# A change to a kernel

A Trainium2 kernel in raw Bass. Each change is traced through the code before it is run; then its result is given, and at the end why.

## The inputs

From the reference program:

~~~python
kernel_name = 'mk_vit_tower_d2_tok_img1024_r4_329e6b'
~~~

The reference program's inputs, by name, type and shape:

~~~text
x: float32 [32, 3, 96, 96]
L0_tok_ln1_g: float32 [768]
L0_tok_ln1_b: float32 [768]
L0_tok_W_proj: float32 [768, 256]
L0_tok_b_proj: float32 [256]
L0_tok_ln2_g: float32 [256]
L0_tok_ln2_b: float32 [256]
L0_tok_cls_token: float32 [1, 1, 256]
L0_tok_pos_emb: float32 [1, 37, 256]
L0_attn_W_Q: float32 [256, 256]
L0_attn_W_K: float32 [256, 256]
L0_attn_W_V: float32 [256, 256]
L0_attn_W_O: float32 [256, 256]
L0_attn_q_ln_w: float32 [16]
L0_attn_q_ln_b: float32 [16]
L0_attn_k_ln_w: float32 [16]
L0_attn_k_ln_b: float32 [16]
L0_attn_sparse_W_V: float32 [16, 16, 128]
L0_attn_sparse_W_O: float32 [16, 128, 16]
L0_ffn_gate_w: float32 [256, 8]
L0_ffn_w1: float32 [8, 256, 1024]
L0_ffn_b1: float32 [8, 1024]
L0_ffn_w2: float32 [8, 1024, 256]
L0_ffn_b2: float32 [8, 256]
L1_attn_W_DQ: float32 [256, 32]
L1_attn_b_DQ: float32 [32]
L1_attn_W_UQ: float32 [32, 1024]
L1_attn_b_UQ: float32 [1024]
L1_attn_W_DKV: float32 [256, 32]
L1_attn_b_DKV: float32 [32]
L1_attn_W_UK: float32 [32, 1024]
L1_attn_b_UK: float32 [1024]
L1_attn_W_UV: float32 [32, 1024]
L1_attn_b_UV: float32 [1024]
L1_attn_W_QR: float32 [32, 256]
L1_attn_b_QR: float32 [256]
L1_attn_W_KR: float32 [256, 32]
L1_attn_b_KR: float32 [32]
L1_attn_W_O: float32 [1024, 256]
L1_attn_b_O: float32 [256]
L1_ffn_router_w: float32 [16, 256]
L1_ffn_gate_up_proj: float32 [16, 256, 512]
L1_ffn_down_proj: float32 [16, 256, 256]
L1_ffn_shared_gate_w: float32 [1024, 256]
L1_ffn_shared_up_w: float32 [1024, 256]
L1_ffn_shared_down_w: float32 [256, 1024]
~~~

## The kernel

This version passes the check below. Parts that the changes do not touch are left out, as marked.

~~~python
import concourse.bass as bass
from concourse import mybir
from contextlib import ExitStack
F32 = mybir.dt.float32
BF16 = mybir.dt.bfloat16
I32 = mybir.dt.int32
U32 = mybir.dt.uint32
ALU = mybir.AluOpType
ACT = mybir.ActivationFunctionType
AX = mybir.AxisListType
P = 128
B, C, HW, PS = 32, 3, 96, 16
G = HW // PS
ED = 256
KC = ED // P
# ... lines 16 to 18 left out
S = NP + 1
TOK = B * S
NT = 10
# ... lines 22 to 26 left out
E0, FF0, NT0 = 8, 1024, 17
# ... lines 28 to 31 left out
class Chain:
    def __init__(self, engine, sem, per=None):
        self.engine, self.sem, self.per, self.base, self.n = engine, sem, per, 0, 0
    def at(self, i):
        assert self.n in (0, self.per), (self.n, self.per)
        self.base, self.n = i * self.per, 0
    def did(self, ins):
        ins.then_inc(self.sem, 1)
        self.n += 1
    def wait(self):
        self.engine.wait_ge(self.sem, self.base + self.n)
# ... lines 43 to 59 left out
def vit_tower(nc, a, out):
    ctx = ExitStack()
    with ctx:
        def sb(name, shape, dt=F32):
            return ctx.enter_context(nc.sbuf_tensor(name, shape, dt))[:]
        def sem(name):
            return ctx.enter_context(nc.semaphore(name))
# ... lines 67 to 72 left out
        xn = sb("xn", [P, NT, ED])
        xT = sb("xT", [P, KC, NT * P])
# ... lines 75 to 79 left out
        before = sb("before", [P, P], BF16)
# ... lines 81 to 84 left out
        eps_col = sb("eps_col", [P, 1])
        stats = sb("stats", [P, NT, 3, 6])
        meanvar = sb("meanvar", [P, NT, 2])
        sd = sb("sd", [P, NT])
        rstd = sb("rstd", [P, NT])
# ... lines 90 to 94 left out
        weight = sb("weight", [P, NT])
# ... lines 96 to 110 left out
        b2 = sb("b2", [E0, ED])
# ... lines 112 to 191 left out
        onehotT = moe.take(NT, P)
# ... lines 193 to 199 left out
        lat_k = at1.take(B * S)
        keys = at1.take(H1 // 2, B * S)
# ... lines 202 to 219 left out
        psum = ctx.enter_context(nc.psum_tensor("psum", [P, 8 * 512], F32))
        def bank(b, n=1):
            return psum[:, 512 * b:512 * (b + n)]
# ... lines 223 to 243 left out
        loads["pos"] = [(h[32 * j:32 * j + 32, t:t + nt, :], pos[:, n:n + nt, :].broadcast_to((32, nt, ED)))
                        for t, nt, j, n in token_runs()]
        cls_pos = xn[0:32, NT - 1, :]
# ... lines 247 to 257 left out
        loads["small"] += [(gate_w0, rows("L0_ffn_gate_w")), (router1, a["L1_ffn_router_w"]), (b2, a["L0_ffn_b2"])]
# ... lines 259 to 272 left out
        w1v = w1.rearrange("p (e k f) -> p e k f", e=E0, k=KC)
        w2v = w2.rearrange("p (e c n) -> p e c n", e=E0, n=ED)
        W1 = a["L0_ffn_w1"].rearrange("e (k p) f -> p e k f", p=P)
        W2 = a["L0_ffn_w2"].rearrange("e (c p) n -> p e c n", p=P)
        loads["w1"] = [(w1v[:, e], W1[:, e]) for e in range(E0)]
        loads["w2"] = [(w2v[:, e], W2[:, e]) for e in range(E0)]
# ... lines 279 to 286 left out
        load_sem = {name: sem(f"ld_{name}") for name in loads}
        def arrived(engine, name, n=None):
            engine.wait_ge(load_sem[name], 16 * (len(loads[name]) if n is None else n))
        (prep_zeroed, consts_ready, averages_ready, prep_mm, prep_out, tiled_ready, folded, ln1_stats, ln1_sd,
         patch_ready, patch_mm, patchT_ready, z_mm, z_taken, ln2_stats, ln2_sd, pos_ready, embedded,
# ... lines 292 to 298 stand in the diff
         s1_mm, s1_taken, p1_exp, p1_sum, p1_norm, t1_mm, pT1_ready, c1_mm, c1_taken, o1_mm, bias_added,
         w_mm, w_ready, shg_mm, shu_mm, silu_ready, sT_ready, sho_mm, sho_taken, stored, xscaled) = [sem(n) for n in """
         prep_zeroed consts_ready averages_ready prep_mm prep_out tiled_ready folded ln1_stats ln1_sd
         patch_ready patch_mm patchT_ready z_mm z_taken ln2_stats ln2_sd pos_ready embedded
# ... lines 303 to 309 stand in the diff
         s1_mm s1_taken p1_exp p1_sum p1_norm t1_mm pT1_ready c1_mm c1_taken o1_mm bias_added
         w_mm w_ready shg_mm shu_mm silu_ready sT_ready sho_mm sho_taken stored xscaled""".split()]
        rows_loaded = [[sem(f"rows_loaded{l}{s}") for s in range(2)] for l in range(2)]
        rows_mm = [sem(f"rows_mm{l}") for l in range(2)]
        rowsT_ready = [sem(f"rowsT_ready{l}") for l in range(2)]
        hid_mm = [sem(f"hid_mm{l}") for l in range(2)]
        hid_ready = [sem(f"hid_ready{l}") for l in range(2)]
        hidT_mm = [sem(f"hidT_mm{l}") for l in range(2)]
        hidT_ready = [sem(f"hidT_ready{l}") for l in range(2)]
        y_mm = [sem(f"y_mm{l}") for l in range(2)]
        y_ready = [sem(f"y_ready{l}") for l in range(2)]
        y_stored = [[sem(f"y_stored{l}{s}") for s in range(2)] for l in range(2)]
        experts_done = sem("experts_done")
        spread, reshuffled, tile_order = sem("spread"), sem("reshuffled"), sem("tile_order")
        def to_tiles(c):
            y = yT[:, c, :].rearrange("p (n b) -> p n b", b=B)
            o = ctxT[:, c, :].rearrange("p (n b) -> p n b", b=B)
            yield (o[:, 0:4 * G, :].rearrange("p (t j) b -> p t j b", j=4),
                   y[:, 1:1 + 4 * G, :].rearrange("p (j t) b -> p t j b", j=4))
            late_o = o[:, 4 * G:6 * G, :].rearrange("p (u w r) b -> p w u r b", w=2, r=2)
            late_y = y[:, 1 + 4 * G:1 + 6 * G, :].rearrange("p (r w u) b -> p w u r b", r=2, w=2)
# ... lines 331 to 336 stand in the diff
        SCALE0, SCALE1 = HD0 ** -0.5, (DK + DC) ** -0.5
        PREP = ["q", "k", "v", "mix", "woT", "uk0", "uk1", "uq", "woe", "uv", "keyT", "router", "b1", "valO",
                "bias_o"]
        MIX = PREP.index("mix")
# ... lines 341 to 346 stand in the diff
        @block.sync
        def _(sp):
            def load(name, part=slice(None)):
                with nc.allow_non_contiguous_dma(reason="columns of a few vectors"):
                    for dst, src in loads[name][part]:
                        sp.dma_start(dst, src).then_inc(load_sem[name], 16)
# ... lines 353 to 355 left out
            sp.wait_ge(prep_zeroed, 1)
# ... lines 357 to 361 left out
            for l in range(2):
                zx = sorted_x[l].rearrange("(n p) e -> p n e", p=P)
                for n in range(0, nt_of[l], 8):
                    m = min(8, nt_of[l] - n)
                    sp.dma_start(zx[:, n:n + m, :], zero[:, 0:m * ED].rearrange("p (n e) -> p n e", e=ED))\
                      .then_inc(zero_stored, 16)
            sp.wait_ge(zero_stored, 16 * 7)
            sp.wait_ge(embedded, 1)
            load("w1", slice(0, E0 - 1))
            sp.wait_ge(qk_norm, len(QK))
            load("w2", slice(0, E0 // 2))
            sp.wait_ge(c_taken, PAIRS)
            for hd in range(H0):
                r = HD0 * (hd % 8)
                sp.dma_start(shuffled.rearrange("d (q h) b -> h d q b", h=H0)[hd],
                             ctxT[r:r + HD0, hd // 8, :].rearrange("p (q b) -> p q b", b=B)).then_inc(spread, 16)
            sp.wait_ge(spread, 16 * H0)
            for hd in range(H0):
                r = HD0 * (hd % 8)
                sp.dma_start(yT[r:r + HD0, hd // 8, :], shuffled[:, S * hd:S * hd + S, :]
                             .rearrange("d q b -> d (q b)")).then_inc(reshuffled, 16)
            sp.wait_ge(o_mm, NT)
            load("w1", slice(E0 - 1, E0))
            load("w2", slice(E0 // 2, E0))
            def experts(l):
                xs = sorted_x[l].rearrange("(t p) e -> p t e", p=P)
                def front(i, s, k):
                    sp.wait_ge(rows_mm[l], i)
                    sp.dma_start(rows_in[:, s:s + 1, :], xs[:, bass.ds(i, 1), :]).then_inc(rows_loaded[l][s], 16)
                sp.wait_ge(scattered, 16 * NT * (l + 1))
# ... lines 392 to 398 stand in the diff
            load("shared", slice(0, 2))
# ... lines 400 to 410 stand in the diff
        def _(pool):
            ch = Chain(pool, sem("pool_chain"))
            def zeroed(*views):
                for v in views:
# ... lines 415 to 418 left out
            for v, at in ((bias_u, DC), (bias_u, 64 + DC), (bias_k, 2 * DC)):
                ch.did(pool.affine_select(out=v[:], in_=v[:], pattern=[[0, 1]], compare_op=ALU.not_equal,
                                          fill=1.0, base=-at, channel_multiplier=1))
                ch.wait()
            pool.memset(ones_row[:], 1.0).then_inc(prep_zeroed, 1)
            def select(v, pattern, op, fill, base, mult):
                ch.did(pool.affine_select(out=v, in_=v, pattern=pattern, compare_op=op, fill=fill, base=base,
                                          channel_multiplier=mult))
# ... lines 427 to 432 left out
            ch.did(pool.memset(eps_col[:], EPS))
# ... lines 434 to 439 left out
            ch.did(pool.iota(iota_e[:], pattern=[[1, 34]], base=0, channel_multiplier=0,
                             allow_small_or_imprecise_dtypes=True))
            ch.did(pool.iota(thresholds[:], pattern=[[P, NT]], base=0, channel_multiplier=0,
# ... lines 443 to 448 left out
            pool.tensor_tensor(out=hp, in0=hp, in1=ln2_b.rearrange("p (o e) -> p o e", o=1)
                               .broadcast_to((P, NCUT, ED)), op=ALU.add).then_inc(pos_ready, 1)
            arrived(pool, "cls")
            pool.tensor_tensor(out=h[0:32, NT - 1, :], in0=h[0:32, NT - 1, :], in1=cls_pos, op=ALU.add)\
# ... lines 453 to 462 left out
            ln_tok = xT.rearrange("p k (n b) -> p k b n", b=B)
            def front(i, s, k):
                pool.wait_ge(v_mm, i)
                for k in range(KC):
                    ins = pool.tensor_copy(xv[:, s, k, :].rearrange("p (j n) -> p j n", j=2)[:, :, 0:S],
                                           ln_tok[:, k, bass.ds(i * 2, 2), 0:S])
                    ins.then_inc(xv_ready, 1)
                pool.wait_ge(s_mm, i)
                for c in range(KC):
                    pool.tensor_tensor(
# ... lines 473 to 476 left out
                        op=ALU.mult).then_inc(k_ready, 1)
            def back(i, s, k):
                pool.wait_ge(p_sum, i + 1)
                pv = p_ring[:, s, :, 0:S]
                pool.tensor_tensor(out=pv, in0=pv, in1=sm[:, s, :].rearrange("p (g o) -> p g o", o=1)
                                   .broadcast_to((P, 16, S)), op=ALU.mult).then_inc(p_norm, 1)
            pipelined(pool, PAIRS, (front, 0), (back, 1))
            def scatter(l):
                pool.wait_ge(slots_ready, l + 1)
                pool.wait_ge(zero_stored, 16 * 7)
                for t in range(NT):
                    n = P if t < NT - 1 else B
                    pool.indirect_dma_start(
                        out=sorted_x[l], out_offset=bass.IndirectOffsetOnAxis(
                            ap=slot[0:n, l, t:t + 1].bitcast(U32), axis=0),
                        in_=xn[0:n, t, :], in_offset=None).then_inc(scattered, 16)
            def store_rows(l):
                ys = sorted_y[l].rearrange("(t p) e -> p t e", p=P)
                def store(i, s, k):
                    pool.wait_ge(y_ready[l], i + 1)
                    pool.dma_start(ys[:, bass.ds(i, 1), :], rows_out[:, s:s + 1, :]).then_inc(y_stored[l][s], 16)
                pipelined(pool, nt_of[l], (store, 0))
            def gather(l):
                for s in range(2):
                    pool.wait_ge(y_stored[l][s], 16 * ((nt_of[l] + 1 - s) // 2))
                pool.wait_ge(scattered, 16 * NT * (l + 1))
                for t in range(NT):
                    n = P if t < NT - 1 else B
# ... lines 505 to 511 stand in the diff
            pool.wait_ge(y_mm[0], NT0 + 1)
            pool.wait_ge(bias2_mm, NT)
            for v in (lat_u, lat_v, u_ring, lk_ring, p1_ring, ctx1T):
                ch.did(pool.memset(v, 0.0))
# ... lines 516 to 525 left out
            def back1(i, s, k):
# ... lines 527 to 529 left out
                pool.tensor_tensor(out=pv, in0=pv, in1=sm1[:, s, :].rearrange("p (g o) -> p g o", o=1)
                                   .broadcast_to((P, 8, S)), op=ALU.mult).then_inc(p1_norm, 1)
# ... lines 532 to 536 left out
        def _(act):
            def evacuated(sems, dst, src, **kw):
                ins = act.activation(dst, src, ACT.Copy)
                ins.then_inc(sems, 1)
            act.wait_ge(prep_mm, 1)
            evacuated(prep_out, bias_z, bank(6)[:, 0:ED])
            def ln1_deviation(n, t0, t1):
                act.wait_ge(ln1_stats, n + 1)
                act.activation(sd[:, t0:t1], meanvar[:, t0:t1, 1], ACT.Sqrt, bias=eps_col[:, 0:1])\
                   .then_inc(ln1_sd, 1)
            ln1_deviation(0, 0, G)
            for t in range(NCUT):
                act.wait_ge(patch_mm, t + 1)
                if t >= 2:
                    act.wait_ge(z_mm, t - 1)
                act.activation(patchT[:, t % 2].rearrange("p c n -> p (c n)"),
                               bank(2 * (t % 2), 2)[:, 0:PD], ACT.Copy).then_inc(patchT_ready, 1)
                if t == G - 1:
                    ln1_deviation(1, G, NCUT)
# ... lines 556 to 568 stand in the diff
                    continue
                act.wait_ge(prep_mm, n + 2)
                src = pb(n)
                two = lambda v: v.rearrange("p k e -> p (k e)")
                if what in ("q", "k", "v", "woT", "woe"):
                    dst = {"q": qT, "k": kT, "v": vT, "woT": woT, "woe": woe}[what]
                    evacuated(prep_out, two(dst), src)
                elif what == "router":
                    evacuated(prep_out, two(routerT1[:]), src[:, 0:KC * E1])
                elif what == "b1":
                    evacuated(prep_out, two(b1T[:]), src[:, 0:E0 * FF0 // P])
                elif what in ("uk0", "uk1"):
                    m = 4 * (what == "uk1")
                    evacuated(prep_out, two(ukT[:, m:m + 4, :]), src)
                elif what in ("uq", "uv"):
                    evacuated(prep_out, two(uqT if what == "uq" else uvT), src[:, 0:H1 * (DC + 1)])
                elif what == "keyT":
                    evacuated(prep_out, keyT[:].rearrange("p a (r n) -> p (a r) n", r=2)[:, :, 0:DC + 1],
                              src[:, 0:H1 * (DC + 1)].rearrange("p (g n) -> p g n", g=H1))
                elif what == "valO":
                    evacuated(prep_out, two(valO[:]), src)
                elif what == "bias_o":
                    evacuated(prep_out, bias_o[:], src[:, 0:ED])
            layernorm(0)
            def sd_of(v):
                n = BLOCKS[QK[v][2]][1]
                act.wait_ge(var_mm, v + 1)
                act.activation(sq[:, v % QKR, 0:n], bank(QKR + v % QKR)[:, 0:n], ACT.Sqrt, bias=eps_col[:, 0:1])\
                   .then_inc(sd_ready, 1)
            def key_affine(v):
# ... lines 599 to 601 left out
                part = kn[:, c].rearrange("p b n -> p n b")[:, c0 // B:(c0 + n) // B, :]
                act.activation(part, part, ACT.Identity, scale=k_w[:, 0:1], bias=k_b[:, 0:1]).then_inc(khead_ready, 1)
            for v, (_, _, blk) in enumerate(QK):
# ... lines 605 to 608 left out
                act.activation(raw[:, v % QKR, 0:n], bank(v % QKR)[:, 0:n], ACT.Copy).then_inc(sq_ready, 1)
# ... lines 610 to 619 left out
            def queries(i, s, k):
                act.wait_ge(s_mm, i)
                for half in range(2):
                    r = slice(64 * half, 64 * half + 64)
                    act.activation(q_ring[r, s, :, :, QP * half:QP * half + S],
                                   qn[r, :, bass.ds(i * 2, 2), :], ACT.Identity,
                                   scale=q_w[r, 0:1], bias=q_b[r, 0:1]).then_inc(q_ready, 1)
            def values(i, s, k):
                act.wait_ge(v_mm, i + 2)
                act.wait_ge(c_mm, i)
                for half in range(2):
                    for j in range(2):
                        cols = lambda v: v.rearrange("p (g two d) -> p g two d", two=2, d=HD0)[:, :, half, :]
                        act.activation(cols(v_ring[64 * half:64 * half + 64, s, j, :]),
                                       cols(bank(6)[64 * j:64 * j + 64, 0:ED]), ACT.Copy).then_inc(v_ready, 1)
# ... lines 635 to 638 left out
            def back(i, s, k):
                act.wait_ge(t_mm, i + 2)
                act.wait_ge(c_mm, i)
                act.activation(pT[s], bank(4, 2).rearrange("p (g n) -> p g n", n=QP)[:, :, 0:S], ACT.Copy)\
# ... lines 643 to 645 left out
            for dst, src in to_tiles(0):
                act.activation(dst, src, ACT.Copy).then_inc(tile_order, 1)
            layernorm(1)
            act.wait_ge(top_ready, 1)
            act.activation(logits[:, :, 0:E0], logits[:, :, 0:E0], ACT.Exp).then_inc(gate_ready, 1)
            for n in range(3):
                act.wait_ge(ohT_mm, n + 1)
                m = min(4, NT - 4 * n)
                act.activation(onehotT[0:E0, 4 * n:4 * n + m, :].rearrange("p t n -> p (t n)"),
                               bank(5 + n)[0:E0, 0:P * m], ACT.Copy).then_inc(ohT_ready, 1)
            act.wait_ge(slots_ready, 1)
            def xfront(i, s, k):
                act.wait_ge(rows_mm[0], i + 2)
                act.activation(rowsT[:, s], bank(0)[:, 0:KC * P].rearrange("p (k n) -> p k n", k=KC), ACT.Copy)\
                   .then_inc(rowsT_ready[0], 1)
            def xback(i, s, k):
# ... lines 662 to 665 left out
                for c in range(FF0 // P):
                    act.activation(hidT[:, s, c, :], bank(4, 2)[:, P * c:P * c + P], ACT.Gelu,
                                   bias=b1f[:, bass.ds(e * (FF0 // P) + c, 1)]).then_inc(hidT_ready[0], 1)
# ... lines 669 to 672 left out
            for which in range(2):
                for c0, n in BLOCKS:
# ... lines 675 to 679 left out
                    act.activation(dst, bank(v % 2)[:, 0:n].rearrange("p (n b) -> p n b", b=B), ACT.Identity,
                                   bias=(bias_k if which else bias_u)[:, 0:1]).then_inc(lat_ready, 1)
                    v += 1
            for v in range(12):
                c0, n = BLOCKS[v % 3]
                act.wait_ge(keys_mm, v + 1)
                act.activation(keys[:, v // 3, c0:c0 + n], bank(2 + v % 2)[:, 0:n], ACT.Copy).then_inc(keys_ready, 1)
            def queries1(i, s, k):
                act.wait_ge(s1_mm, i)
                for half in range(2):
                    r = slice(64 * half, 64 * half + 64)
                    act.activation(u_ring[r, s, :, QP * half:QP * half + QP],
                                   lat_u[r, bass.ds(i * 2, 2), :], ACT.Copy).then_inc(u_ready, 1)
            def values1(i, s, k):
                act.wait_ge(lv_mm, i + 2)
                act.wait_ge(c1_mm, i)
                for half in range(2):
                    for j in range(2):
                        act.activation(lat_v[64 * half:64 * half + 64, s, j, DC * half:DC * half + DC],
                                       bank(6)[64 * j:64 * j + 64, 0:DC], ACT.Copy).then_inc(lv_ready, 1)
# ... lines 700 to 711 left out
            act.activation(weight[:], top[:], ACT.Sigmoid).then_inc(gate_ready, 1)
            for v in range(12):
# ... lines 714 to 718 left out
                act.activation(dst, bank(v % 2), ACT.Copy).then_inc(w_ready, 1)
# ... lines 720 to 734 left out
            def xback1(i, s, k):
                act.wait_ge(hidT_mm[1], i + 2)
                act.wait_ge(y_mm[1], i)
                act.activation(hidT[:, s, 0:2, :].rearrange("p c n -> p (c n)"), bank(4)[:, 0:2 * P], ACT.Copy)\
# ... lines 739 to 741 left out
        def _(dve):
            ch = Chain(dve, sem("dve_chain"))
# ... lines 744 to 751 left out
            ch.did(dve.tensor_scalar(average[:], blk, 1.0 / HD0, None, ALU.mult))
            ch.wait()
            dve.tensor_tensor(out=centre[:], in0=ident[:], in1=average[:], op=ALU.subtract).then_inc(averages_ready, 1)
            def patch_of(t):
                return x_a[:, :, :, PS * t:PS * t + PS] if t < G else x_b[:, :, :, PS * (t - G):PS * (t - G) + PS]
            def ln1(t0, t1):
                for t in range(t0, t1):
                    for c in range(C):
                        ch.did(dve.bn_stats(stats[:, t, c, :], patch_of(t)[:, c]))
                ch.wait()
                for t in range(t0, t1):
                    last = dve.bn_aggr(meanvar[:, t, :], stats[:, t, :, :].rearrange("p c s -> p (c s)"))
# ... lines 764 to 767 left out
            for c in range(PC):
                last = dve.tensor_scalar(wg_proj[:, c, :], w_proj[:, c, :], ln1_g[:, c:c + 1], None, ALU.mult)
            last.then_inc(folded, 1)
            dve.wait_ge(ln1_sd, 1)
            ch.did(dve.reciprocal(rstd[:, 0:G], sd[:, 0:G]))
            ch.wait()
            def norm1(t):
                if t >= 2:
                    dve.wait_ge(patch_mm, t - 1)
                dve.tensor_scalar(patch[:, t % 2].rearrange("p (c i w) -> p c i w", c=C, i=PS), patch_of(t),
                                  meanvar[:, t, 0:1], rstd[:, t:t + 1], ALU.subtract, ALU.mult).then_inc(patch_ready, 1)
            def take_z(t):
# ... lines 780 to 782 left out
                dve.tensor_tensor(out=xn[:, t, :], in0=bank(4 + t % 2)[:, 0:ED], in1=bias_z, op=ALU.add)\
                   .then_inc(z_taken, 1)
            norm1(0)
            for t in range(1, NCUT):
                if t == G:
# ... lines 788 to 790 left out
                    ch.did(dve.reciprocal(rstd[:, G:NCUT], sd[:, G:NCUT]))
# ... lines 792 to 796 left out
            for t in range(NCUT):
                ch.did(dve.bn_stats(stats[:, t, 0, :], xn[:, t, :]))
            ch.wait()
            for t in range(NCUT):
                last = dve.bn_aggr(meanvar[:, t, :], stats[:, t, 0, :])
            last.then_inc(ln2_stats, 1)
            arrived(dve, "attn0")
            ch.did(dve.tensor_reduce(sv_w[0:H0, :], sparse_v[0:H0], axis=AX.X, op=ALU.add))
            ch.did(dve.tensor_reduce(so_w[0:H0, :], sparse_o[0:H0].rearrange("p k d -> p d k"), axis=AX.X, op=ALU.add))
            ch.wait()
            for dst, src in ((tiled_v, sv_w), (tiled_o, so_w)):
                last = dve.tensor_copy(dst[0:H0, :].rearrange("p (r d) -> p r d", d=HD0), over(src[0:H0, :], 8))
            last.then_inc(tiled_ready, 1)
            dve.wait_ge(ln2_sd, 1)
            ch.did(dve.reciprocal(rstd[:, 0:NCUT], sd[:, 0:NCUT]))
            ch.wait()
            for t in range(NCUT):
                ch.did(dve.tensor_scalar(xn[:, t, :], xn[:, t, :], meanvar[:, t, 0:1], rstd[:, t:t + 1],
                                         ALU.subtract, ALU.mult))
            ch.wait()
            dve.wait_ge(prep_mm, 1 + PREP.index("mix") + 1)
            dve.scalar_tensor_tensor(out=blockM, in0=bank(7 - PREP.index("mix") % 2)[:, 0:P], scalar=1.0 / (P * P),
                                     in1=blk, op0=ALU.mult, op1=ALU.mult).then_inc(mixed, 1)
            dve.wait_ge(pos_ready, 2)
            for t in range(NCUT):
                ch.did(dve.tensor_tensor(out=xn[:, t, :], in0=xn[:, t, :], in1=ln2_g, op=ALU.mult))
            ch.wait()
            for t in range(NCUT):
                last = dve.tensor_tensor(out=h[:, t, :], in0=h[:, t, :], in1=xn[:, t, :], op=ALU.add)
                ch.did(last)
            ch.wait()
            dve.sem_inc(embedded, 1)
# ... lines 829 to 847 stand in the diff
                dve.wait_ge(sd_ready, v + 1)
                ch.did(dve.reciprocal(sq[:, v % QKR, 0:n], sq[:, v % QKR, 0:n]))
                ch.wait()
                dst = (kn if which else qn)[:, c].rearrange("p b n -> p n b")[:, c0 // B:(c0 + n) // B, :]
                if v == 0:
                    dve.wait_ge(embedded, 1)
                r3 = raw[:, v % QKR, 0:n].rearrange("p (n b) -> p n b", b=B)
                s3 = sq[:, v % QKR, 0:n].rearrange("p (n b) -> p n b", b=B)
                if which:
                    dve.tensor_tensor(out=dst, in0=r3, in1=s3, op=ALU.mult).then_inc(qk_norm, 1)
# ... lines 858 to 860 left out
                n0 = c0 // B
                for t in range(n0 // 4, (n0 + n // B) // 4):
# ... lines 863 to 869 left out
                if n0 + n // B == S:
                    parts.append((seq[:, 0:1, :], S - 1 - n0, 1))
                for q, (d, q0, m) in enumerate(parts):
                    ins = dve.tensor_tensor(out=d, in0=r3[:, q0:q0 + m, :], in1=s3[:, q0:q0 + m, :], op=ALU.mult)
                ins.then_inc(qk_norm, 1)
            chf = Chain(dve, sem("dve_chain_max0"), 1)
            chs = Chain(dve, sem("dve_chain_sum0"), 1)
            dve.wait_ge(at0_zeroed, 1)
            def fmax(i, s, k):
# ... lines 879 to 885 left out
                dve.tensor_tensor(out=p_ring[:, s, :, 0:S].rearrange("p (j g) n -> p j g n", j=2), in0=sc,
                                  in1=mx[:, s, :].rearrange("p (j g o) -> p j g o", j=2, o=1)
                                  .broadcast_to((P, 2, 8, S)), op=ALU.subtract).then_inc(s_taken, 1)
            def fctx(i, s, k):
                dve.wait_ge(c_mm, i + 2)
                dve.tensor_copy(ctxT.rearrange("p c (n b) -> p c b n", b=B)[:, :, bass.ds(i * 2, 2), :],
                                bank(7)[:, 0:4 * S].rearrange("p (c j n) -> p c j n", c=2, j=2)).then_inc(c_taken, 1)
            def fsum(i, s, k):
                chs.at(i)
                dve.wait_ge(p_exp, i + 1)
                chs.did(dve.tensor_reduce(sm[:, s, :], p_ring[:, s, :, 0:S], axis=AX.X, op=ALU.add))
# ... lines 897 to 915 stand in the diff
                dve.wait_ge(logits_mm, l + 1)
                ch.did(dve.tensor_copy(lg, bank(4)[:, 0:NT * E].rearrange("p (t e) -> p t e", e=E)))
                ch.wait()
                ch.did(dve.tensor_reduce(top[:], lg, axis=AX.X, op=ALU.max))
# ... lines 920 to 924 left out
                if l == 0:
                    dve.tensor_tensor(out=lg, in0=lg, in1=wide(top[:], E), op=ALU.subtract).then_inc(top_ready, 1)
                ch.did(dve.scalar_tensor_tensor(out=mk, in0=mk, scalar=-64.0, in1=over(iota_e[:, 0:E], NT),
                                                op0=ALU.mult, op1=ALU.add))
# ... lines 929 to 941 left out
                if l == 0:
                    ch.did(dve.tensor_reduce(weight[:], lg, axis=AX.X, op=ALU.add))
                    ch.wait()
                    ch.did(dve.reciprocal(weight[:], weight[:]))
                else:
                    for t in range(NT):
                        ch.did(dve.tensor_scalar(xn[:, t, :], xn[:, t, :], weight[:, t:t + 1], None, ALU.mult))
# ... lines 949 to 955 left out
                ch.did(dve.tensor_reduce(tl, over_e, axis=AX.X, op=ALU.add))
                ch.wait()
                ch.did(dve.tensor_tensor(out=base_tmp[:, 0:E, 0:E], in0=lower_e[:, 0:E, 0:E], in1=over(tl, E),
                                         op=ALU.mult))
                ch.wait()
                ch.did(dve.tensor_reduce(bs, base_tmp[:, 0:E, 0:E], axis=AX.X, op=ALU.add))
                ch.wait()
                ch.did(dve.tensor_tensor(out=en, in0=bs, in1=tl, op=ALU.add))
                ch.did(dve.scalar_tensor_tensor(out=mk, in0=over(bs, NT), scalar=float(P), in1=rank,
                                                op0=ALU.mult, op1=ALU.add))
                ch.wait()
                ch.did(dve.tensor_tensor(out=mk, in0=mk, in1=oh, op=ALU.mult))
                ch.did(dve.tensor_tensor(out=tile_cmp[0:1, 0:nt, 0:E - 1], in0=wide(iota_e[0:1, 0:nt], E - 1),
                                         in1=over(end_e[0:1, 0:E - 1], nt), op=ALU.is_ge))
                ch.wait()
                ch.did(dve.tensor_reduce(slot_f[:], mk, axis=AX.X, op=ALU.add))
                ch.did(dve.tensor_reduce(tile_e_f[0:1, 0:nt], tile_cmp[0:1, 0:nt, 0:E - 1], axis=AX.X, op=ALU.add))
                ch.wait()
                ch.did(dve.tensor_copy(slot[:, l, :], slot_f[:]))
                ch.did(dve.tensor_copy(tile_e[0:1, l, 0:nt], tile_e_f[0:1, 0:nt]))
# ... lines 976 to 978 left out
            def take_hid0(i, s, k):
                dve.wait_ge(hidT_mm[0], i)
                for half in range(2):
                    dve.wait_ge(hid_mm[0], i * 2 + half + 1)
                    dve.tensor_copy(hid[:, s, 512 * half:512 * half + 512], bank(2 + half)).then_inc(hid_ready[0], 1)
            def take_y(l):
                def body(i, s, k):
                    dve.wait_ge(y_mm[l], i + 2)
                    dve.wait_ge(y_stored[l][s], k * 16)
# ... lines 988 to 1002 stand in the diff
            chf1 = Chain(dve, sem("dve_chain_max1"), 1)
            chs1 = Chain(dve, sem("dve_chain_sum1"), 1)
            dve.wait_ge(at1_zeroed, 1)
            def fmax1(i, s, k):
# ... lines 1007 to 1012 left out
                dve.tensor_tensor(out=p1_ring[:, s, :, 0:S], in0=sc, in1=wide(mx1[:, s, :], S),
                                  op=ALU.subtract).then_inc(s1_taken, 1)
            def fctx1(i, s, k):
                dve.wait_ge(c1_mm, i + 2)
                for j in range(2):
                    ins = dve.tensor_copy(
                        ctx1T.rearrange("p r (n b) -> p r b n", b=B)[:, :, bass.ds(i * 2 + j, 1), 0:S]
                        .rearrange("p r o n -> p r (o n)"),
                        bank(7)[:, 2 * S * j:2 * S * j + 2 * S].rearrange("p (r n) -> p r n", r=2))
                    ins.then_inc(c1_taken, 1)
            def fsum1(i, s, k):
                chs1.at(i)
                dve.wait_ge(p1_exp, i + 1)
                chs1.did(dve.tensor_reduce(sm1[:, s, :], p1_ring[:, s, :, 0:S], axis=AX.X, op=ALU.add))
# ... lines 1027 to 1034 stand in the diff
            v = 0
            for bl, (c0, n) in enumerate(BLOCKS):
                for f in range(SF // P):
                    dve.wait_ge(silu_ready, v + 1)
                    dve.wait_ge(shu_mm, v + 1)
                    if bl and f == 0:
                        dve.wait_ge(sho_mm, t_done)
                    dve.tensor_tensor(out=sT[:, f, 0:n], in0=bank(2 + v % 2)[:, 0:n], in1=sg[:, v % 2, 0:n],
                                      op=ALU.mult).then_inc(sT_ready, 1)
                    v += 1
                for t in range(c0 // P, (c0 + n + P - 1) // P):
                    m = min(P, TOK - t * P)
                    dve.wait_ge(sho_mm, t + 1)
                    dve.tensor_tensor(out=h[0:m, t, :], in0=h[0:m, t, :], in1=bank(4 + t % 4)[0:m, 0:ED], op=ALU.add)\
                       .then_inc(sho_taken, 1)
                    t_done = t + 1
            def take_hid1(i, s, k):
                dve.wait_ge(hidT_mm[1], i)
                dve.wait_ge(silu1, i + 1)
# ... lines 1054 to 1065 stand in the diff
                for n, (l, r) in enumerate(terms):
                    last = pe.matmul(dst, l, r, start=n == 0, stop=n == len(terms) - 1)
                return last
            for ahead in (v_mm, s_mm, c_mm, t_mm, lv_mm, s1_mm, c1_mm, t1_mm, *rows_mm, *hidT_mm, *y_mm):
                pe.sem_inc(ahead, 1)
# ... lines 1071 to 1073 left out
            product(bank(6)[:, 0:ED], [(ln1_b[:, c:c + 1].broadcast_to((P, P)), w_proj[:, c, :]) for c in range(PC)]
                    + [(ones_row[0:1, :], b_proj[0:1, :])]).then_inc(prep_mm, 1)
            pe.wait_ge(folded, 1)
            for t in range(NCUT + 1):
# ... lines 1078 to 1085 left out
                if t:
# ... lines 1087 to 1090 left out
                    product(bank(4 + u % 2)[:, 0:ED], [(patchT[:, u % 2, c, :], wg_proj[:, c, :]) for c in range(PC)])\
# ... lines 1092 to 1096 left out
            def turned(dst, src, ident_n=P):
                return pe.transpose(dst, src, ident[0:ident_n, 0:ident_n])
            for n, what in enumerate(PREP):
# ... lines 1100 to 1118 left out
                elif what == "b1":
                    last = turned(b[:, 0:E0 * FF0 // P], b1_rows[:], E0 * FF0 // P)
# ... lines 1121 to 1135 left out
                elif what == "valO":
                    for hd in range(H1):
                        r, half = 32 * (hd // 2), hd % 2
                        last = pe.matmul(b[r:r + 32, ED * half:ED * half + ED], uvT[:, hd, 0:DC], wo1_raw[:, hd, :],
                                         start=True, stop=True)
                elif what == "bias_o":
                    last = product(b[:, 0:ED], [(uvT[:, hd, DC:DC + 1].broadcast_to((P, P)), wo1_raw[:, hd, :])
# ... lines 1143 to 1151 left out
            def layernorm(n):
                for t in range(NT):
                    pe.wait_ge(xn_ready, NT * n + t + 1)
                    if t >= 4:
                        pe.wait_ge(xT_ready, NT * n + t - 3)
                    for k in range(KC):
                        last = turned(bank(t % 4)[:, P * k:P * k + P], xn[:, t, P * k:P * k + P])
                    last.then_inc(xT_mm, 1)
                pe.wait_ge(xT_ready, NT * (n + 1))
            layernorm(0)
            pe.wait_ge(prep_out, prep_done(len(PREP) - 1))
            for v in range(len(QK) + 1):
                if v < len(QK):
# ... lines 1165 to 1169 left out
                    product(bank(v % QKR)[:, 0:n], [(w[:, k, P * c:P * c + P], xT[:, k, c0:c0 + n]) for k in range(KC)])\
# ... lines 1171 to 1180 left out
            def scores0(i, s, k):
                pe.wait_ge(xv_ready, i * 2 + 2)
                pe.wait_ge(v_ready, i * 4)
                product(bank(6)[:, 0:ED], [(xv[:, s, c, :], vT[:, c, :]) for c in range(KC)]).then_inc(v_mm, 1)
# ... lines 1185 to 1199 left out
            def context0(i, s, k):
                pe.wait_ge(pT_ready, i + 1)
                pe.wait_ge(v_ready, i * 4 + 4)
                pe.wait_ge(c_taken, i)
                for g in range(8):
                    j, c, pair = g // 4, g // 2 % 2, g % 2
                    for half in range(2):
                        r = 32 * (half * 2 + pair)
                        heads = c * 4 + half * 2 + pair
                        last = pe.matmul(bank(7)[r:r + 32, (2 * c + j) * S:(2 * c + j) * S + S],
                                         v_ring[:, s, j, 32 * heads:32 * heads + 32], pT[s][:, 2 * g + half, :],
                                         start=True, stop=True)
                last.then_inc(c_mm, 1)
            pipelined(pe, PAIRS, (turn0, 2), (scores0, 0), (context0, 2))
            pe.wait_ge(c_taken, PAIRS)
            def heads_out(tokens, w, done, before_):
                for t in range(NT):
                    m = P if t < NT - 1 else B
                    if t >= 4:
                        pe.wait_ge(o_taken, before_ + t - 3)
                    product(bank(t % 4)[0:m, 0:ED], [(tokens(c, t), w[:, c, :]) for c in range(2)])\
                        .then_inc(done, 1)
            pe.wait_ge(tile_order, 8)
            heads_out(lambda c, t: ctxT[:, c, P * t:P * t + (P if t < NT - 1 else B)], woe, o_mm, 0)
            layernorm(1)
            def route(l):
                E = e_of[l]
                w = gate_w0 if l == 0 else routerT1
                for t in range(NT):
                    last = product(bank(4)[:, E * t:E * t + E], [(xT[:, k, P * t:P * t + P], w[:, k, :])
# ... lines 1230 to 1242 left out
            for n in range(3):
                m = min(4, NT - 4 * n)
                for t in range(4 * n, 4 * n + m):
                    last = turned(bank(5 + n)[0:E0, P * (t - 4 * n):P * (t - 4 * n) + P], onehot_f[:, t, :])
# ... lines 1247 to 1258 left out
            def hidden0(i, s, k):
                e = pe.value_load(tile_e[0:1, 0, bass.ds(i, 1)], min_val=0, max_val=E0 - 1)
                pe.wait_ge(rowsT_ready[0], i + 1)
                for half in range(2):
                    pe.wait_ge(hid_ready[0], i * 2 + half)
                    product(bank(2 + half), [(rowsT[:, s, c, :], w1[:, bass.ds(e * (KC * FF0) + FF0 * c + 512 * half, 512)])
# ... lines 1265 to 1270 left out
                last.then_inc(hidT_mm[0], 1)
            def out0(i, s, k):
                e = pe.value_load(tile_e[0:1, 0, bass.ds(i, 1)], min_val=0, max_val=E0 - 1)
                pe.wait_ge(hidT_ready[0], i * 8 + 8)
                pe.wait_ge(y_ready[0], i)
                product(bank(6)[:, 0:ED], [(hidT[:, s, c, :], w2[:, bass.ds(e * (FF0 // P * ED) + ED * c, ED)])
                                           for c in range(FF0 // P)]).then_inc(y_mm[0], 1)
            pipelined(pe, NT0, (turn_rows(0), 0), (turn_hidden0, 2), (hidden0, 1), (out0, 2))
            for t in range(NT):
                pe.wait_ge(o_taken, NT + max(0, t - 3))
                pe.matmul(bank(t % 4)[:, 0:ED], onehotT[0:E0, t, :], b2[:], start=True, stop=True).then_inc(bias2_mm, 1)
            layernorm(2)
            v = 0
            for w in (down_u, down_k):
                for c0, n in BLOCKS:
                    if v >= 2:
                        pe.wait_ge(lat_ready, v - 1)
                    product(bank(v % 2)[:, 0:n], [(w[:, k, :], xT[:, k, c0:c0 + n]) for k in range(KC)])\
# ... lines 1289 to 1315 left out
            def context1(i, s, k):
# ... lines 1317 to 1319 left out
                for g in range(4):
                    j, half = g // 2, g % 2
                    last = pe.matmul(bank(7)[64 * half:64 * half + 64, 2 * S * j:2 * S * j + 2 * S],
# ... lines 1323 to 1327 left out
            heads_out(lambda c, t: ctx1T[:, c, P * t:P * t + (P if t < NT - 1 else B)], valO, o1_mm, 2 * NT)
            layernorm(3)
# ... lines 1330 to 1332 left out
            for v in range(12):
                if v >= 2:
                    pe.wait_ge(w_ready, v - 1)
                for q in range(4):
                    if v < 8:
                        f, m = 4 * (v % 2) + q, v % 4 // 2
                        src = (g_raw if v < 4 else up_raw)[:, f, P * m:P * m + P]
                    else:
                        f, m = 2 * (v - 8) + q // 2, q % 2
                        src = d_raw[:, m, P * f:P * f + P]
                    last = turned(bank(v % 2)[:, P * q:P * q + P], src)
# ... lines 1344 to 1346 left out
            for bl, (c0, n) in enumerate(BLOCKS):
                for f in range(SF // P):
                    if v >= 2:
                        pe.wait_ge(silu_ready, v - 1)
                    product(bank(v % 2)[:, 0:n], [(gT[:, k, P * f:P * f + P], xT[:, k, c0:c0 + n]) for k in range(KC)])\
# ... lines 1352 to 1354 left out
                    product(bank(2 + v % 2)[:, 0:n], [(upT[:, k, P * f:P * f + P], xT[:, k, c0:c0 + n])
# ... lines 1356 to 1358 left out
                for t in range(c0 // P, (c0 + n + P - 1) // P):
# ... lines 1360 to 1362 left out
                    product(bank(4 + t % 4)[0:m, 0:ED], [(sT[:, f, P * t - c0:P * t - c0 + m], dT[:, f, :])
# ... lines 1364 to 1367 left out
            def hidden1(i, s, k):
# ... lines 1369 to 1371 left out
                product(bank(2 + s), [(rowsT[:, s, c, :], gate_up[:, bass.ds(e * (KC * 2 * FF1) + 2 * FF1 * c, 2 * FF1)])
# ... lines 1373 to 1379 left out
            def out1(i, s, k):
                e = pe.value_load(tile_e[0:1, 1, bass.ds(i, 1)], min_val=0, max_val=E1 - 1)
                pe.wait_ge(hidT_ready[1], i + 1)
                pe.wait_ge(y_ready[1], i)
# ... lines 1384 to 1400 left out
~~~

## The check

Each version is built for the chip and then run in the instruction-level simulator with its race detector on. The run must end, and the outputs must be finite and agree with the reference within bounds. A version can fail by a data race, a semaphore race, a deadlock, NaN or inf, wrong values, a read of memory that it has not written, or a refusal by the build. The simulator fills memory that was never written with NaN and refuses most reads of bytes that still belong to an earlier tile.

## Change 1, to the kernel above

~~~diff
--- before.py
+++ after.py
@@ -292,7 +292,7 @@
          ln_stats, ln_sd, xn_ready, xT_mm, xT_ready,
          qk_mm, sq_ready, var_mm, sd_ready, qk_norm, khead_ready, at0_zeroed,
          xv_ready, v_mm, v_ready, q_ready, k_ready, s_mm, s_taken, p_exp, p_sum, p_norm, t_mm, pT_ready, c_mm,
-         c_taken, o_mm, o_taken, gathered,
+         c_taken, o_mm, o_taken,
          logits_mm, top_ready, gate_ready, onehot_ready, rank_mm, slots_ready, zero_stored, scattered, ohT_mm, ohT_ready,
          bias2_mm,
          lat_mm, lat_ready, keys_mm, keys_ready, at1_zeroed, u_ready, lk_ready, lv_mm, lv_ready,
@@ -303,7 +303,7 @@
          ln_stats ln_sd xn_ready xT_mm xT_ready
          qk_mm sq_ready var_mm sd_ready qk_norm khead_ready at0_zeroed
          xv_ready v_mm v_ready q_ready k_ready s_mm s_taken p_exp p_sum p_norm t_mm pT_ready c_mm
-         c_taken o_mm o_taken gathered
+         c_taken o_mm o_taken
          logits_mm top_ready gate_ready onehot_ready rank_mm slots_ready zero_stored scattered ohT_mm ohT_ready
          bias2_mm
          lat_mm lat_ready keys_mm keys_ready at1_zeroed u_ready lk_ready lv_mm lv_ready
@@ -331,6 +331,7 @@
             for w in range(2):
                 yield late_o[:, w], late_y[:, w]
             yield o[:, S - 1, :], y[:, 0, :]
+        gathered = [sem(f"gathered{t}") for t in range(NT)]
         silu1, mixed = sem("silu1"), sem("mixed")
         QK = [(which, c, n) for which in range(2) for c in range(KC) for n in range(len(BLOCKS))]
         SH = [(n, f) for n in range(len(BLOCKS)) for f in range(SF // P)]
@@ -341,6 +342,7 @@
         def prep_done(n):
             return 1 + n + 1 - (n >= MIX)
         NCUT = 9
+        HALVES = [(0, 5), (5, NT)]
         e_of = [E0, E1]
         nt_of = [NT0, NT1]
         block = ctx.enter_context(nc.Block())
@@ -392,7 +394,8 @@
                 pipelined(sp, nt_of[l], (front, 0))
             experts(0)
             sp.wait_ge(y_mm[0], NT0 + 1)
-            sp.wait_ge(gathered, 16 * NT)
+            for t in range(NT):
+                sp.wait_ge(gathered[t], 16)
             load("gate_up")
             load("down")
             sp.wait_ge(o1_mm, NT)
@@ -400,11 +403,13 @@
             load("shared", slice(2, 3))
             sp.wait_ge(sho_mm, NT)
             experts(1)
-            sp.wait_ge(experts_done, 1)
             n = 0
             for t, nt, j, tok in token_runs():
+                if j == 0:
+                    sp.wait_ge(experts_done, t + nt)
                 sp.dma_start(out[:, tok:tok + nt, :], h[32 * j:32 * j + 32, t:t + nt, :]).then_inc(stored, 16)
                 n += 1
+            sp.wait_ge(experts_done, NT)
             sp.dma_start(out[:, 0, :], h[0:32, NT - 1, :]).then_inc(stored, 16)
             sp.wait_ge(stored, 16 * (n + 1))
         @block.gpsimd
@@ -505,7 +510,7 @@
                     pool.indirect_dma_start(
                         out=xn[0:n, t, :], out_offset=None, in_=sorted_y[l],
                         in_offset=bass.IndirectOffsetOnAxis(ap=slot[0:n, l, t:t + 1].bitcast(U32), axis=0))\
-                        .then_inc(gathered, 16)
+                        .then_inc(gathered[t], 16)
             scatter(0)
             store_rows(0)
             gather(0)
@@ -556,13 +561,15 @@
             act.wait_ge(ln2_stats, 1)
             act.activation(sd[:, 0:NCUT], meanvar[:, 0:NCUT, 1], ACT.Sqrt, bias=eps_col[:, 0:1]).then_inc(ln2_sd, 1)
             def layernorm(n):
-                act.wait_ge(ln_stats, n + 1)
-                act.activation(sd[:, :], meanvar[:, :, 1], ACT.Sqrt, bias=eps_col[:, 0:1]).then_inc(ln_sd, 1)
-                for t in range(NT):
-                    act.wait_ge(xT_mm, NT * n + t + 1)
-                    act.activation(xT[:, :, P * t:P * t + P],
-                                   bank(t % 4)[:, 0:KC * P].rearrange("p (k n) -> p k n", k=KC),
-                                   ACT.Copy).then_inc(xT_ready, 1)
+                for half, (t0, t1) in enumerate(HALVES):
+                    act.wait_ge(ln_stats, 2 * n + half + 1)
+                    act.activation(sd[:, t0:t1], meanvar[:, t0:t1, 1], ACT.Sqrt, bias=eps_col[:, 0:1])\
+                       .then_inc(ln_sd, 1)
+                    for t in range(t0, t1):
+                        act.wait_ge(xT_mm, NT * n + t + 1)
+                        act.activation(xT[:, :, P * t:P * t + P],
+                                       bank(t % 4)[:, 0:KC * P].rearrange("p (k n) -> p k n", k=KC),
+                                       ACT.Copy).then_inc(xT_ready, 1)
             pb = lambda n: bank(7 - n % 2)
             for n, what in enumerate(PREP):
                 if what == "mix":
@@ -829,19 +836,22 @@
             arrived(dve, "small")
             dve.tensor_tensor(out=k_of[:], in0=block16[:, 0:4, 0], in1=block16[:, 4:8, 0], op=ALU.add)\
                .then_inc(khead_ready, 1)
-            def layernorm(n):
-                for t in range(NT):
-                    ch.did(dve.bn_stats(stats[:, t, 0, :], h[:, t, :]))
-                ch.wait()
-                for t in range(NT):
-                    last = dve.bn_aggr(meanvar[:, t, :], stats[:, t, 0, :])
-                last.then_inc(ln_stats, 1)
-                dve.wait_ge(ln_sd, n + 1)
-                ch.did(dve.reciprocal(rstd[:], sd[:]))
-                ch.wait()
-                for t in range(NT):
-                    dve.tensor_scalar(xn[:, t, :], h[:, t, :], meanvar[:, t, 0:1], rstd[:, t:t + 1],
-                                      ALU.subtract, ALU.mult).then_inc(xn_ready, 1)
+            def layernorm(n, bring=None):
+                for half, (t0, t1) in enumerate(HALVES):
+                    if bring:
+                        bring(t0, t1)
+                    for t in range(t0, t1):
+                        ch.did(dve.bn_stats(stats[:, t, 0, :], h[:, t, :]))
+                    ch.wait()
+                    for t in range(t0, t1):
+                        last = dve.bn_aggr(meanvar[:, t, :], stats[:, t, 0, :])
+                    last.then_inc(ln_stats, 1)
+                    dve.wait_ge(ln_sd, 2 * n + half + 1)
+                    ch.did(dve.reciprocal(rstd[:, t0:t1], sd[:, t0:t1]))
+                    ch.wait()
+                    for t in range(t0, t1):
+                        dve.tensor_scalar(xn[:, t, :], h[:, t, :], meanvar[:, t, 0:1], rstd[:, t:t + 1],
+                                          ALU.subtract, ALU.mult).then_inc(xn_ready, 1)
             layernorm(0)
             for v, (which, c, bl) in enumerate(QK):
                 c0, n = BLOCKS[bl]
@@ -897,19 +907,19 @@
                 chs.wait()
                 dve.reciprocal(sm[:, s, :], sm[:, s, :]).then_inc(p_sum, 1)
             pipelined(dve, PAIRS, (fmax, 0), (fctx, 2), (fsum, 0))
-            def add_heads(base, n_done):
-                for t in range(NT):
-                    dve.wait_ge(base, t + 1)
-                    m = P if t < NT - 1 else B
-                    ins = dve.tensor_tensor(out=h[0:m, t, :], in0=h[0:m, t, :], in1=bank(t % 4)[0:m, 0:ED],
-                                            op=ALU.add)
-                    ins.then_inc(o_taken, 1)
-                dve.wait_ge(o_taken, n_done)
+            def add_heads(made, taken):
+                def bring(t0, t1):
+                    for t in range(t0, t1):
+                        dve.wait_ge(made, t + 1)
+                        m = P if t < NT - 1 else B
+                        dve.tensor_tensor(out=h[0:m, t, :], in0=h[0:m, t, :], in1=bank(t % 4)[0:m, 0:ED],
+                                          op=ALU.add).then_inc(o_taken, 1)
+                    dve.wait_ge(o_taken, taken + t1)
+                return bring
             dve.wait_ge(reshuffled, 16 * H0)
             for dst, src in to_tiles(1):
                 dve.tensor_copy(dst, src).then_inc(tile_order, 1)
-            add_heads(o_mm, NT)
-            layernorm(1)
+            layernorm(1, add_heads(o_mm, 0))
             def route(l):
                 E, nt = e_of[l], nt_of[l]
                 lg, mk, oh = logits[:, :, 0:E], mask[:, :, 0:E], onehot[:, :, 0:E]
@@ -988,15 +998,19 @@
                     dve.tensor_copy(rows_out[:, s, :], bank(6)[:, 0:ED]).then_inc(y_ready[l], 1)
                 return body
             pipelined(dve, NT0, (take_hid0, 1), (take_y(0), 2))
-            dve.wait_ge(gathered, 16 * NT)
+            def add_gated(src, t):
+                return dve.scalar_tensor_tensor(out=h[:, t, :], in0=src, scalar=weight[:, t:t + 1],
+                                                in1=h[:, t, :], op0=ALU.mult, op1=ALU.add)
             for t in range(NT):
                 dve.wait_ge(bias2_mm, t + 1)
-                ch.did(dve.tensor_tensor(out=xn[:, t, :], in0=xn[:, t, :], in1=bank(t % 4)[:, 0:ED], op=ALU.add))
-                ch.wait()
-                dve.scalar_tensor_tensor(out=h[:, t, :], in0=xn[:, t, :], scalar=weight[:, t:t + 1],
-                                         in1=h[:, t, :], op0=ALU.mult, op1=ALU.add).then_inc(o_taken, 1)
+                add_gated(bank(t % 4)[:, 0:ED], t).then_inc(o_taken, 1)
             dve.wait_ge(o_taken, 2 * NT)
-            layernorm(2)
+            def add_experts(t0, t1):
+                for t in range(t0, t1):
+                    dve.wait_ge(gathered[t], 16)
+                    ch.did(add_gated(xn[:, t, :], t))
+                ch.wait()
+            layernorm(2, add_experts)
             dve.wait_ge(xn_ready, 3 * NT)
             ch.did(dve.tensor_tensor(out=h[:], in0=h[:], in1=over(bias_o[:], NT), op=ALU.add))
             ch.wait()
@@ -1027,8 +1041,7 @@
                 chs1.wait()
                 dve.reciprocal(sm1[:, s, :], sm1[:, s, :]).then_inc(p1_sum, 1)
             pipelined(dve, PAIRS, (fmax1, 0), (fctx1, 2), (fsum1, 0))
-            add_heads(o1_mm, 3 * NT)
-            layernorm(3)
+            layernorm(3, add_heads(o1_mm, 2 * NT))
             dve.wait_ge(xT_mm, 4 * NT)
             route(1)
             t_done = 0
@@ -1054,12 +1067,12 @@
                 dve.tensor_tensor(out=hid[:, s, FF1:2 * FF1], in0=bank(2 + s)[:, FF1:2 * FF1], in1=hid[:, s, 0:FF1],
                                   op=ALU.mult).then_inc(hid_ready[1], 1)
             pipelined(dve, NT1, (take_hid1, 1), (take_y(1), 3))
-            dve.wait_ge(gathered, 2 * 16 * NT)
             dve.wait_ge(sho_taken, NT)
             for t in range(NT):
                 m = P if t < NT - 1 else B
-                last = dve.tensor_tensor(out=h[0:m, t, :], in0=h[0:m, t, :], in1=xn[0:m, t, :], op=ALU.add)
-            last.then_inc(experts_done, 1)
+                dve.wait_ge(gathered[t], 2 * 16)
+                dve.tensor_tensor(out=h[0:m, t, :], in0=h[0:m, t, :], in1=xn[0:m, t, :], op=ALU.add)\
+                   .then_inc(experts_done, 1)
         @block.tensor
         def _(pe):
             def product(dst, terms):
~~~

### Trace

1. The diff in order.
- `gathered` leaves the unpacked list of names and the string of names. It becomes `[sem(f"gathered{t}") for t in range(NT)]`, ten semaphores.
- `HALVES = [(0, 5), (5, NT)]` is new.
- SP waits for each `gathered[t]` at 16 before `load("gate_up")`.
- The final stores wait on `experts_done` by tile, at `j == 0`.
- Pool's gather increments `gathered[t]`.
- ACT `layernorm` runs in two halves over `sd`, `meanvar`, `ln_stats`, `ln_sd`, `xT` and banks 0..3.
- DVE `layernorm` does the same over `h`, `stats`, `meanvar`, `rstd` and `xn`, with an optional `bring`.
- `add_heads` becomes a `bring` closure reading banks 0..3 and incrementing `o_taken`.
- The layer 0 expert sum is split: `add_gated` on the bank first, then on `xn`.
- `layernorm(3)` takes `add_heads(o1_mm, 2 * NT)`.
- The last add increments `experts_done` once per tile.

2. Names. The name leaves both lists, so the unpacking still matches. The net growth is nine semaphores. The printed list holds about a hundred names, and the remaining groups add some dozens, well under the 256 per core that the Trainium skill gives.

3. `gathered[t]` carries layer 0 (to 16) and layer 1 (to 32). Could layer 1's increments meet a wait for 16? Gather 1 waits for `y_stored[1]`, which needs `y_ready[1]` from DVE, after DVE's layer 0 waits. The rows it needs also come through SP's `experts(1)`, after SP's waits. Both waits for 16 precede the second increment, and the waits for 32 take the full sum. Closed.

4. Semaphore values of the split layernorm. For n=1, half 0: DVE raises `ln_stats` to 3, ACT waits for 2*1+0+1 = 3, `ln_sd` becomes 3, and DVE waits for 3. Half 1 uses 4 on both sides. For n=3 the values are 7 and 8. The counts agree. `h` is complete before `bn_stats`, because `bring` ends in `dve.wait_ge(o_taken, taken + t1)`: 5 then 10 for n=1, and 25 then 30 for n=3. With 20 as base from the bias loop, PE's `before_` of `2 * NT` also agrees.

5. Does the split deadlock? PE `heads_out` at t=9 waits for `o_taken` >= 0 + 9 - 3 = 6. DVE gives 5 in `bring(0, 5)`, runs half 0 of the norm needing only ACT's Sqrt, and then enters `bring(5, 10)`. Tile 5 needs `o_mm` >= 6, and PE reaches that product with `o_taken` >= 2. So `o_taken` reaches 6 and PE finishes t=9. ACT's half 0 copies need `xT_mm` 11..15. PE's transposes for these need `xn_ready` 11..15, which half 0 gave, and at t=4 `xT_ready` >= 11, which ACT gives. Then ACT does the second Sqrt. No cycle.

6. The same interleaving must be checked on the banks. `heads_out` places tile t in `bank(t % 4)`: tiles 8 and 9 end in banks 0 and 1, and tiles 6 and 7 in banks 2 and 3. PE then goes directly into `layernorm(1)`, with no omitted lines between the two calls, and writes `turned(bank(t % 4)...)` for t=0 into bank 0. Its waits are `pe.wait_ge(xn_ready, NT * n + t + 1)` and, only for t >= 4, `xT_ready`. What keeps t=0 away from tile 8 before DVE has read it?

7. Before the change, `xn_ready` could reach 11 only after `add_heads` had taken all ten tiles, so the `xn_ready` wait implied `o_taken` = 10. Now DVE's half 0 raises `xn_ready` from 10 to 15 after taking tiles 0..4 only. PE's strongest earlier knowledge is `o_taken` >= 6 from t=9, which says tiles 0..5 were read. DVE still has `in1=bank(t % 4)[0:m, 0:ED]` to do for tiles 6, 7, 8 and 9, in banks 2, 3, 0 and 1.

8. Trip by trip: PE issues product 9 into bank 1 and then the wait for `xn_ready` >= 11, already met. It transposes into bank 0, while DVE has tile 5 done and tiles 6 and 7 ahead of tile 8 in bank 0. PE t=1 needs 12 and writes bank 1 over tile 9. PE t=2 needs 13 and writes bank 2 over tile 6, and t=3 needs 14 and writes bank 3 over tile 7. All four waits are met by half 0. No printed wait orders the DVE reads of tiles 6..9 before these writes. The Trainium skill's PSUM page says a TensorE write and a VectorE read on the same bank and quadrant at once is a collision, and that the chip does not arbitrate. The bytes themselves also overlap: columns 0 to 255 of the bank in both accesses.

9. Could `o_mm` or ACT order it? `o_mm` orders PE before DVE only. ACT's `xT_ready` is waited for only from t=4, and ACT itself waits on PE for these tiles, not on DVE's reads. The suspicion stands. The same shape repeats with `o1_mm` and `layernorm(3)`.

10. Layer 0 experts. w*(xn + bank) + h equals the two `add_gated` steps. `in0` in PSUM with `in1` in SBUF is one PSUM tensor, which is legal. `dve.wait_ge(o_taken, 2 * NT)` completes the first sum before `add_experts`, and all banks are taken there before `xn_ready` passes 20, so `layernorm(2)` has no such hole. Half 0 writes `xn` tiles 0..4, each after its `gathered[t]` wait, while later gathers write other tiles.

11. Last stores. `experts_done` rises in tile order and SP waits for `t + nt`; whether each group of runs begins with j == 0 depends on `token_runs`, whose lines are left out. The class token waits for `NT`.

12. Weighing: counts, progress and arithmetic hold. The fault is the lost ordering between DVE's reads of banks 0..3 for tiles 6..9 and PE's transposes of `layernorm(1)`. It is unordered on every schedule, so a race detector should report it there, before output values are compared. Wrong values would be its consequence, ranked second.

Verdict before the run: it fails with a data race (chance of passing: 4 in 100).

### Result

The version failed with a data race.

~~~text
PsumBankConflict: PSUM bank conflict (core 0): PE WRITE(psum) and the earlier DVE READ(psum) both use PSUM bank 0, partitions 0-31, and nothing orders them: the earlier instruction is DVE instruction #301 and engine PE is only synchronized with DVE instructions through #298.
Prior Instruction I-2452 : DVE TensorTensor wait:S[o_mm]>=9 out=[dt.float32@h_set+2048:[[2560, 128], [1, 256]]] in=[dt.float32@h_set+2048:[[2560, 128], [1, 256]], dt.float32@psum_set:[[4096, 128], [1, 256]]] op=AluOpType.add  update:S[o_taken]++1
Current Instruction I-3787 :  PE Matmult wait:S[xn_ready]>=11 out=[dt.float32@psum_set:[[4096, 128], [1, 128]]] in=[dt.float32@ident_set:[[128, 128], [1, 128]], dt.float32@xn_set:[[2560, 128], [1, 128]]] start_tensor_calc=True stop_tensor_calc=True is_transpose=True tile_size=(128, 128) tile_position=(0, 0) 
~~~

## Trying a fix

Steps 7 and 8 found it: DVE #301 is the tile 8 add (`o_mm` >= 9) reading bank 0; PE, at `xn_ready` >= 11, knows DVE only through #298. One repair is to give PE `o_taken` >= 10 before `layernorm(1)`, and 30 before `layernorm(3)`; the shared helper covers both.

~~~diff
--- before.py
+++ after.py
@@ -1164,4 +1164,5 @@
                 last.then_inc(prep_mm, 1)
             def layernorm(n):
+                pe.wait_ge(o_taken, NT * n)
                 for t in range(NT):
                     pe.wait_ge(xn_ready, NT * n + t + 1)
~~~

Before its transposes PE now waits for `o_taken` of 0, 10, 20 and 30, the totals after each round of adds. All products are issued by then, and DVE's half 0 needs only ACT's Sqrt, so `bring(5, 10)` can finish and no cycle forms. The later increments of `o_taken` follow new PE products. The halves keep their split on DVE and ACT. What remains is a second fault hidden by the first, in the stores or in left-out lines. Chance of passing: 88 in 100.

The patched version passed the check.

The run confirms that the added wait clears the conflict; the patched version was not run on a chip. "`o_taken` >= 10 before `layernorm(1)`" asks for one more than t=0 needs: 9 is enough there, and 10 is needed from t=1. The only safe overlap that the patch gives up at `layernorm(1)` and `layernorm(3)` is that of the t=0 transposes into bank 0 with the tile 9 add from bank 1; the `HALVES` split stays. No run tested the `layernorm(3)` wait alone, and at `layernorm(2)` the bias adds already give 20.

## Why change 1 failed

The rule that decides the case is on the Trainium skill's PSUM page: accesses by two engines to one bank and quadrant must be kept apart in time, and the chip does not do it. Before the change `add_heads` ended in `dve.wait_ge(o_taken, n_done)` ahead of any normalization, so PE's wait for `xn_ready` also covered the bank reads. On a chip the result could be wrong: for accesses that overlap in time the page describes a collision error and wrong read data, and the transpose can also overwrite sums not yet added.

The trace in hindsight. The forecast was right. Step 7 decided it, by naming the implication that `xn_ready` used to carry and PE's remaining knowledge of `o_taken` >= 6; step 8 then named the pair in the message. The values in steps 4 and 5 recount correctly (3 and 4, 7 and 8; 6 at t=9; `xT_ready` 11 at t=4). Step 2 is loose: "about a hundred names" is 87 in the printed rows after the change, and its total rests partly on left-out lines, as does step 11 on `token_runs`. The failing run settles neither step 11 nor the repeat at `layernorm(3)` in step 9. The patched version keeps the same semaphores and the same final stores, and both passed the check there; it also orders `layernorm(3)`, so no run shows that repeat failing.

To carry over. When a stage is split so that its ready count rises earlier, list what the old wait on that count implied for other buffers, and check each PSUM bank that the waiting engine rewrites against reads now left for the second part.
